# Sixteen-head attention gating a two-layer windowed-attention and MLP branch

A Trainium2 kernel in Tile, and a series of changes to it. Each change is traced through the code, then its result is given.

The kernel writes its instructions through `drive`, which resumes Python generators in the order of a modelled clock and holds each one back until the names it waits for are in `done`. One stream (`project`, `stack_all`, `maxima_all`, `attend_all`) runs full attention over 64 batch and head pairs, first computing every row maximum and then exponentiating with that maximum placed in rows 48 and 49 of `sq`. The other stream, `gen_b`, runs two layers of windowed attention and a gated MLP, and the last MLP combines its result with the attention output and `x`. TensorE's matrix products work on high and low parts of their operands, ScalarE evaluates `Exp`, and VectorE and GpSimd do the subtractions, reductions and products. Tile pools supply SBUF and PSUM slots per tag, DRAM tiles carry data between stages, and Tile generates the semaphores from the traced reads and writes.

## The inputs

The reference program's inputs, by name, type and shape:

~~~text
L0_attn_x: float32 [4, 1024, 256]
L0_attn_w_qkv: float32 [768, 256]
L0_attn_w_out: float32 [256, 256]
L0_ffn_wqkv: float32 [2, 256, 1536]
L0_ffn_q_scale: float32 [2, 64]
L0_ffn_k_scale: float32 [2, 64]
L0_ffn_wo: float32 [2, 512, 256]
L0_ffn_ln_g: float32 [2, 256]
L0_ffn_ln_b: float32 [2, 256]
L0_ffn_w1: float32 [2, 256, 1364]
L0_ffn_b1: float32 [2, 1364]
L0_ffn_w2: float32 [2, 682, 256]
L0_ffn_b2: float32 [2, 256]
~~~

## The kernel

This version passes the check below. Parts that the changes do not touch are left out, as marked.

~~~python
from contextlib import ExitStack
import concourse.bass as bass
import concourse.tile as tile
from concourse import mybir
from concourse._compat import with_exitstack
from concourse.masks import make_identity
F32 = mybir.dt.float32
F32R = mybir.dt.float32r
BF16 = mybir.dt.bfloat16
F16 = mybir.dt.float16
AF = mybir.ActivationFunctionType
ALU = mybir.AluOpType
AX = mybir.AxisListType
PSUM = bass.MemoryType.PSUM
DRAM = bass.MemoryType.DRAM
P = 128
B, N, D = 4, 1024, 256
NC = N // P
DH = 16
HALF = 8
VW = 3 * DH + 1
LAYERS = 2
HEADS, DHL = 8, 64
INNER = HEADS * DHL
HID = 682
NKT = 6
TAIL = HID - 5 * P
W1T = 11 * P
BLK = 512
EPS = 1e-5
MASKED = -1.0e30
LOG2 = 0.6931471805599453
LIFT_A = 16 * LOG2
LIFT_B = 12 * LOG2
def f32(ap):
    return ap.bitcast(F32)
def top(ap):
    return ap.bitcast(BF16).rearrange("p (n t) -> p n t", t=2)[:, :, 1]
# ... lines 39 to 55 left out
):
    nc = tc.nc
    const = ctx.enter_context(tc.tile_pool(name="const", bufs=1))
    dram = ctx.enter_context(tc.tile_pool(name="dram", bufs=1, space=DRAM))
    psM = ctx.enter_context(tc.tile_pool(name="psM", bufs=2, space=PSUM))
    psS = ctx.enter_context(tc.tile_pool(name="psS", bufs=2, space=PSUM))
    psO = ctx.enter_context(tc.tile_pool(name="psO", bufs=1, space=PSUM))
    psB = ctx.enter_context(tc.tile_pool(name="psB", bufs=3, space=PSUM))
    def bank(name):
        return psB.tile([P, 512], F32, tag="b", name=name)
    def bank_a(name):
        return psM.tile([P, 512], F32, tag="m", name=name)
    nc.scalar.preload_act_table_set("natural_log_exp_and_others")
    ident = const.tile([P, P], F32, name="ident")
    make_identity(nc, ident)
    mask = const.tile([P, 3, P], F32, name="mask")
# ... lines 72 to 81 left out
    rope_sb = const.tile([P, NC, 2, DH], F32, name="rope_sb")
    nc.sync.dma_start(rope_sb, rope)
    zrow = const.tile([1, D], F32, name="zrow")
    nc.gpsimd.memset(zrow, 0.0)
    def rows_of(name):
        return [dram.tile([1 + N, D], F32, name=f"{name}{b}") for b in range(B)]
    def pad(tiles):
        for t in tiles:
            nc.sync.dma_start(t[0:1, :], zrow)
# ... lines 91 to 93 left out
    qk_d = [dram.tile([2, 2 * P, N], F32, name=f"qk{i}") for i in range(2)]
    wa_d = dram.tile([2, 2, P, 2, 3 * P], F32, name="wa")
    z2_d = dram.tile([2, N // D, D], F32, name="z2")
    for i in range(2):
        for k in range(N // D):
            nc.sync.dma_start(z2_d[i, k : k + 1], zrow)
    o_d = [dram.tile([N, D], F32, name=f"o{b}") for b in range(B)]
    tab_d = [dram.tile([NC, P, 4, DHL], F32, name=f"tab{layer}") for layer in range(LAYERS)]
    def rsqrt(pool, v, shape, name):
        y0 = pool.tile(shape, F32, tag="rq0", name=f"{name}a")
        t = pool.tile(shape, F32, tag="rq1", name=f"{name}b")
        y = pool.tile(shape, F32, tag="rq2", name=f"{name}c")
        nc.scalar.activation(y0, v, AF.Ln)
        nc.scalar.activation(y0, y0, AF.Exp, scale=-0.5)
        nc.vector.tensor_tensor(t, y0, y0, ALU.mult)
        nc.vector.scalar_tensor_tensor(t, t, -0.5, v, ALU.mult, ALU.mult)
        nc.vector.scalar_tensor_tensor(y, t, 1.5, y0, ALU.add, ALU.mult)
        return y
    def split(hi, lo, src, lo_eng=None):
        nc.scalar.copy(hi, src)
        (lo_eng or nc.vector).tensor_tensor(lo, src, f32(hi), ALU.subtract)
    def mm3(out, ah, al, bh, bl, start, stop):
        for k, (l, r) in enumerate(((ah, bh), (ah, bl), (al, bh))):
            nc.tensor.matmul(out, lhsT=l, rhs=r, start=start and k == 0, stop=stop and k == 2)
    a1 = ctx.enter_context(tc.tile_pool(name="a1", bufs=1))
    a2 = ctx.enter_context(tc.tile_pool(name="a2", bufs=2))
    a3 = ctx.enter_context(tc.tile_pool(name="a3", bufs=3))
    a4 = ctx.enter_context(tc.tile_pool(name="a4", bufs=5))
    NSTACK = 3
    stacks = []
    for i in range(NSTACK):
        sq = a1.tile([P, N], F32R, name=f"sq{i}")
        sk = a1.tile([P, N], F32R, name=f"sk{i}")
        nc.gpsimd.memset(f32(sq), 0.0)
        nc.gpsimd.memset(f32(sk), 0.0)
        nc.gpsimd.memset(f32(sk)[32:64, :], 1.0)
        stacks.append((sq, sk))
    done = {}
    now = {"P": 0.0}
    busy = {e: [(-1.0, 0.0)] for e in "AVG"}
    banks = [0.0] * 3
    def reserve(e, at, cost):
        spans = busy[e]
        while len(spans) > 1 and spans[1][1] < now["P"] - 20.0:
            spans.pop(0)
        for k in range(len(spans)):
            begin = max(at, spans[k][1])
            if k + 1 == len(spans) or begin + cost <= spans[k + 1][0]:
                spans.insert(k + 1, (begin, begin + cost))
                return begin + cost
    def drive(*roots):
        live = [[g, "", (0.0,), late] for g, late in roots]
        while live:
            best = None
            for t in live:
                if any(n not in done for n in t[2] if isinstance(n, tuple)):
                    continue
                at = max([done[n] if isinstance(n, tuple) else n for n in t[2]] + [0.0])
                if "P" in t[1]:
                    at = max(at, now["P"])
                if "|" in t[1]:
                    at = max(at, min(banks))
                key = (max(at, now["P"]), t[3])
                if best is None or key < best[0]:
                    best = (key, at, t)
            assert best, [t[2] for t in live]
            (begin, _), at, t = best
            for part in t[1].split():
                if part == "|":
                    banks[banks.index(min(banks))] = at
                    continue
                e, cost = part[0], float(part[1:])
                if e == "D":
                    at += cost
                elif e == "P":
                    now["P"] = at + cost
                    at = now["P"] + HOP
                else:
                    at = reserve(e, at, cost) + HOP
            tc.cur_priority = FIRST + int(1e3 * (begin + BEHIND * t[3]))
            try:
                said = t[0].send(at if t[1] else None) if t[1] is not None else next(t[0])
            except StopIteration:
                live.remove(t)
                continue
            if isinstance(said, list):
                live += [[g, "", (at,), t[3]] for g in said]
                t[1], t[2] = "", (at,)
            else:
                t[1], t[2] = said[0], said[1:]
    def norm_rows(lp, b, lo, m):
        n = f"{b}_{lo}"
        xt = lp.tile([P, m, D], F32, tag="xt", name=f"xt{n}")
        nc.sync.dma_start(xt, x[b, lo : lo + m * P].rearrange("(c p) d -> p c d", p=P))
        mv = lp.tile([P, m, 2], F32, tag="mv", name=f"mv{n}")
        for k in range(m):
            st = lp.tile([P, 6], F32, tag="st", name=f"st{n}_{k}")
            nc.vector.bn_stats(st, xt[:, k, :])
            nc.vector.bn_aggr(mv[:, k, :], st)
        v = lp.tile([P, m], F32, tag="v", name=f"lv{n}")
        nc.vector.tensor_scalar(v, mv[:, :, 1], EPS, None, ALU.add)
        rs = rsqrt(lp, v, [P, m], f"lrs{n}")
        for k in range(m):
            nc.vector.tensor_scalar(
                xt[:, k, :], xt[:, k, :], mv[:, k, 0:1], rs[:, k : k + 1], ALU.subtract, ALU.mult
            )
        nc.sync.dma_start(xn_d[b][1 + lo : 1 + lo + m * P, :].rearrange("(c p) d -> p c d", p=P), xt)
        for k in range(m):
            done["normed", b, lo // P + k] = now["P"] + 5.0
    wa0 = [a1.tile([P, 2, 3 * P], F32R, tag=f"wq{i}", name=f"wq{i}0") for i in "hl"]
    with tc.tile_pool(name="ln", bufs=4) as lp:
        pad(xn_d[:1])
        ws = []
        for hh in range(2):
            ws.append(lp.tile([P, 2, 3 * P], F32, tag="ws", name=f"ws{hh}"))
            nc.sync.dma_start(ws[hh], w_qkv[hh])
        for i in range(4):
            norm_rows(lp, 0, i * 256, 2)
            if i < 2:
                if i == 0:
                    wh, wl = wa0
                else:
                    wh = lp.tile([P, 2, 3 * P], F32R, tag="wsh", name=f"wsh{i}")
                    wl = lp.tile([P, 2, 3 * P], F32R, tag="wsl", name=f"wsl{i}")
                split(wh, wl, ws[i])
                nc.sync.dma_start(wa_d[i, 0], f32(wh))
                nc.sync.dma_start(wa_d[i, 1], f32(wl))
        pad(xn_d[1:])
    proj = {}
    def project():
        for j in range(2 * B):
            b, hh = divmod(j, 2)
            if j > 1:
                yield "", ("stacked", HALF * (j - 1) - 1)
            wh, wl = wa0
            if j:
                wh, wl = [a1.tile([P, 2, 3 * P], F32R, tag=f"wq{i}", name=f"wq{i}{j}") for i in "hl"]
                nc.sync.dma_start(f32(wh), wa_d[hh, 0])
                nc.sync.dma_start(f32(wl), wa_d[hh, 1])
            w = yield "D3",
            if j > 1:
                yield "", ("attended", HALF * (j - 1) - 1)
            v = a2.tile([P, NC, HALF, VW], BF16, tag="v49", name=f"v49_{j}")
            nc.gpsimd.memset(v[:, :, :, 3 * DH : VW], 1.0)
            proj[j] = v
            h2 = DH // 2
            for c in range(NC):
                n = f"{j}_{c}"
                e = yield "D2.5", ("normed", b, c)
                xc = a2.tile([P, D], F32, tag="xc", name=f"xc{n}")
                nc.sync.dma_start(xc, xn_d[b][1 + c * P : 1 + (c + 1) * P, :])
                e = yield "P.21 A.27 V.34", e
                pt = bank_a(f"xcT{n}")[:, : 2 * P]
                for half in range(2):
                    nc.tensor.transpose(
                        pt[:, half * P : (half + 1) * P], xc[:, half * P : (half + 1) * P], ident
                    )
                th = a2.tile([P, 2 * P], F32R, tag="xch", name=f"xch{n}")
                tl = a2.tile([P, 2 * P], F32R, tag="xcl", name=f"xcl{n}")
                split(th, tl, pt)
                g = yield "P.98 V.74 A.16 V.2 A.2 G1.1", e, w
                pp = bank_a(f"pp{n}")[:, : 3 * P]
                for half in range(2):
                    s = slice(half * P, (half + 1) * P)
                    mm3(pp, th[:, s], tl[:, s], wh[:, half], wl[:, half], half == 0, half == 1)
                qk = pp[:, : 2 * P].rearrange("p (h d) -> p h d", d=DH)
                qa = a3.tile([P, 2 * P], F32, tag="qa", name=f"qa{n}")
                q3 = qa.rearrange("p (h d) -> p h d", d=DH)
                cos = rope_sb[:, c, 0, :].unsqueeze(1).to_broadcast([P, 2 * HALF, DH])
                sin = rope_sb[:, c, 1, :].unsqueeze(1).to_broadcast([P, 2 * HALF, DH])
                rot = a2.tile([P, 2 * HALF, DH], F32, tag="rot", name=f"rot{n}")
                nc.vector.tensor_tensor(q3, qk, cos, ALU.mult)
                nc.vector.tensor_tensor(rot[:, :, :h2], qk[:, :, h2:], sin[:, :, :h2], ALU.mult)
                nc.vector.tensor_tensor(rot[:, :, h2:], qk[:, :, :h2], sin[:, :, h2:], ALU.mult)
                nc.gpsimd.tensor_tensor(q3, q3, rot, ALU.add)
                pv = pp[:, 2 * P :].rearrange("p (h d) -> p h d", d=DH)
                r1 = a2.tile([P, HALF, DH], F32, tag="vr", name=f"vr{n}")
                nc.scalar.copy(v[:, c, :, :DH], pv)
                nc.vector.tensor_tensor(r1, pv, v[:, c, :, :DH], ALU.subtract)
                nc.scalar.copy(v[:, c, :, DH : 2 * DH], r1)
                nc.gpsimd.tensor_tensor(
                    v[:, c, :, 2 * DH : 3 * DH], r1, v[:, c, :, DH : 2 * DH], ALU.subtract
                )
                roped[j, c] = qa
                done["roped", j, c] = g
                if c > 0: yield from turn(j, c - 1)
            yield from turn(j, NC - 1)
            done["turned", j] = now["P"] + 4.0
    roped = {}
    def turn(j, c):
        yield "P.21 A.27 V.34", done["roped", j, c]
        qa = roped.pop((j, c))
        pt = bank_a(f"qkT{j}_{c}")[:, : 2 * P]
        for g in range(2):
            nc.tensor.transpose(pt[:, g * P : (g + 1) * P], qa[:, g * P : (g + 1) * P], ident)
        th = a2.tile([P, 2, P], F32R, tag="th", name=f"th{j}_{c}")
        tl = a2.tile([P, 2, P], F32R, tag="tl", name=f"tl{j}_{c}")
        split(th, tl, pt.rearrange("p (g t) -> p g t", g=2))
        for i, t in enumerate((th, tl)):
            nc.sync.dma_start(
                qk_d[j % 2][i, :, c * P : (c + 1) * P].rearrange("(g p) t -> p g t", p=P), f32(t)
            )
    def slot(a):
        sq, sk = stacks[a % NSTACK]
        return sq, sk
    def stack(a):
        j, h = divmod(a, HALF)
        d = qk_d[j % 2]
        sq, sk = slot(a)
        at = P * (h // 4) + DH * (h % 4)
        for dst, base, parts in ((sq, 0, (0, 0, 1)), (sk, 64, (0, 1, 0))):
            for i, part in enumerate(parts):
                nc.sync.dma_start(
                    f32(dst)[i * DH : (i + 1) * DH, :], d[part, base + at : base + at + DH, :]
                )
        nc.sync.dma_start(f32(sq)[48:50, :].rearrange("p (c d) -> p c d", d=D), z2_d)
    def maxima(a):
        sq, sk = slot(a)
        nm = a2.tile([P, NC, 2], F32, tag="nm", name=f"nm{a}")
        ends = [0.0, 0.0]
        for c in range(NC):
            for n in range(2):
                ends.append((yield "P.22 V.6", ends[-2], ("stacked", a)))
                ps = psM.tile([P, 512], F32, tag="m", name=f"mx{a}_{c}_{n}")
                nc.tensor.matmul(
                    ps, lhsT=sq[:, c * P : (c + 1) * P], rhs=sk[:, n * 512 : (n + 1) * 512],
                    start=True, stop=True,
                )
                nc.vector.tensor_reduce(nm[:, c, n : n + 1], ps, AX.X, ALU.max)
        e = yield "V.6", ends[-1]
        mx = a2.tile([P, NC], F32, tag="nx", name=f"nx{a}")
        mp = a2.tile([P, 2, NC], F32R, tag="mp", name=f"mp{a}")
        nc.vector.tensor_reduce(mx, nm, AX.X, ALU.max, negate=True)
        nc.vector.tensor_scalar(mx, mx, LIFT_A / DH**-0.5, None, ALU.add)
        nc.vector.tensor_copy(mp[:, 0, :], mx)
        nc.vector.tensor_tensor(mp[:, 1, :], mx, f32(mp)[:, 0, :], ALU.subtract)
        e = yield "P.11 A.16 D3.5", e
        pt = bank_a(f"mT{a}")[: 2 * NC, :P]
        nc.tensor.transpose(pt, f32(mp).rearrange("p i c -> p (i c)"), ident)
        mr = a2.tile([2 * NC, P], F32R, tag="mr", name=f"mr{a}")
        nc.scalar.copy(mr, pt)
        for i in range(2):
            nc.sync.dma_start(
                f32(sq)[48 + i : 49 + i, :].rearrange("o (c t) -> o c t", t=P),
                f32(mr)[i * NC : (i + 1) * NC, :],
            )
        done["maxima", a] = e
    o_t = {}
    def attend(a):
# ... lines 343 to 346 left out
        v = proj[j]
        sq, sk = slot(a)
        if a % 4 == 0:
            o_t[g] = a1.tile([P, NC, 4 * DH], F32, tag="oa", name=f"oa{g}")
        acc = psO.tile([P, 512], F32, tag="acc", name=f"acc{a}")
        av = acc[:, : NC * VW].rearrange("p (c w) -> p c w", w=VW)
        def product(kc, n, es, lo):
            for part in range(2):
                src = top(es) if part == 0 else lo
                for c in range(4):
                    nc.tensor.matmul(
                        av[:, 4 * n + c, :],
                        lhsT=src[:, c * P : (c + 1) * P],
                        rhs=v[:, kc, h, :],
                        start=(kc == 0 and n == 0 and part == 0 and c == 0),
                        stop=(kc == NC - 1 and n == 1 and part == 1 and c == 3),
                        skip_group_check=True,
                    )
        before, ends = [], [0.0, 0.0]
        for kc in range(NC):
            for n in range(2):
                ends.append((yield "P.22 A.48", ends[-2]))
                ps = psS.tile([P, 512], F32, tag="s", name=f"sc{a}_{kc}_{n}")
# ... lines 370 to 373 left out
                es = a4.tile([P, 512], F32, tag="es", name=f"es{a}_{kc}_{n}")
                nc.scalar.activation(es, ps, AF.Exp, scale=DH**-0.5)
                low[0] += SPARE[spare[0]]
                on_dve = low[0] >= 1.0
                low[0] -= on_dve
                e = yield ("V.6" if on_dve else "G1.2"), ends[-1]
                lo = a4.tile([P, 512], F16, tag="el", name=f"el{a}_{kc}_{n}")
                (nc.vector if on_dve else nc.gpsimd).tensor_tensor(lo, es, top(es), ALU.subtract)
                before.append((e, (kc, n, es, lo)))
                if len(before) > LAG:
# ... lines 384 to 390 left out
        t = a2.tile([P, NC, DH], F32, tag="ot", name=f"ot{a}")
        nc.vector.tensor_reduce(
            t, av[:, :, : 3 * DH].rearrange("p c (i d) -> p c d i", d=DH), AX.X, ALU.add
        )
        rec = a2.tile([P, NC, 1], F32, tag="orec", name=f"orec{a}")
        nc.vector.reciprocal(rec, av[:, :, 3 * DH : VW])
        at = (h % 4) * DH
        nc.vector.tensor_tensor(
            o_t[g][:, :, at : at + DH], t, rec.to_broadcast([P, NC, DH]), ALU.mult
        )
        if a % 4 == 3:
            nc.sync.dma_start(
                o_d[b][:, g % 4 * 64 : g % 4 * 64 + 64].rearrange("(c p) d -> p c d", p=P), o_t[g]
            )
            done["heads", g] = e + 2.5
        done["attended", a] = e
    low = [0.0]
    spare = [0]
    TOTAL = 2 * B * HALF
    def stack_all():
        for a in range(TOTAL):
            if a >= NSTACK:
                yield "", ("attended", a - NSTACK)
            done["stacked", a] = yield "D6", ("turned", a // HALF)
            stack(a)
    def maxima_all():
        for a in range(TOTAL):
            yield from maxima(a)
    def attend_all():
        for a in range(TOTAL):
            yield from attend(a)
    def load_split(pool, tag, hi, lo, src, name, lo_eng=None):
        n = hi.shape[1]
        for i in range(0, n, 1024):
            m = min(1024, n - i)
            st = pool.tile([P, 1024], F32, tag=tag, name=f"{name}_{i}")
            nc.sync.dma_start(st[:, :m], src[:, i : i + m])
            split(hi[:, i : i + m], lo[:, i : i + m], st[:, :m], lo_eng or nc.gpsimd)
    def attention_phase(layer):
        src = xn_d if layer == 0 else x2_d[layer - 1]
        with tc.tile_pool(name=f"bw{layer}", bufs=1) as wp, tc.tile_pool(
            name=f"b1_{layer}", bufs=1
        ) as p1, tc.tile_pool(name=f"b2_{layer}", bufs=2) as p2, tc.tile_pool(
            name=f"b3_{layer}", bufs=3
        ) as p3, tc.tile_pool(name=f"b4_{layer}", bufs=4) as p4:
            wq_h = wp.tile([P, 2, 3 * INNER], F32R, name=f"wqkvh{layer}")
            wq_l = wp.tile([P, 2, 3 * INNER], F32R, name=f"wqkvl{layer}")
            for half in range(2):
                load_split(p2, "sm", wq_h[:, half], wq_l[:, half], wqkv[layer, :, half], f"wqs{layer}_{half}", nc.gpsimd if layer else nc.vector)
            scl = wp.tile([P, 4, DHL], F32, name=f"scl{layer}")
            nc.sync.dma_start(scl.rearrange("p i d -> p (i d)"), qk_scale[layer].partition_broadcast(P))
            wo_h = wp.tile([P, 4 * D], F32R, name=f"woh{layer}")
            wo_l = wp.tile([P, 4 * D], F32R, name=f"wol{layer}")
            load_split(p2, "sm", wo_h, wo_l, wo[layer], f"wos{layer}")
            RING = 3
            k_h = wp.tile([P, 4, RING, P], F32R, name=f"kh{layer}")
            k_l = wp.tile([P, 4, RING, P], F32R, name=f"kl{layer}")
# ... lines 448 to 452 left out
            def load(i):
                b, c = todo[i]
                n = f"{layer}_{b}_{c}"
                xr = p4.tile([P, D], F32, tag="xr", name=f"xr{n}")
                nc.sync.dma_start(xr, src[b][1 + c * P : 1 + (c + 1) * P, :])
                hs = p2.tile([P, P], F32, tag="hs", name=f"hs{n}")
                nc.sync.dma_start(hs, src[b][c * P : (c + 1) * P, P:])
                tab = p2.tile([P, 4, DHL], F32, tag="tab", name=f"tab{n}")
# ... lines 461 to 467 left out
            def project_chunk(i):
# ... lines 469 to 475 left out
                th = p2.tile([P, 2 * P], F32R, tag="hth", name=f"hth{n}")
                tl = p2.tile([P, 2 * P], F32R, tag="htl", name=f"htl{n}")
# ... lines 478 to 483 left out
                ss = p2.tile([P, 2 * HEADS], F32, tag="ss", name=f"ss{n}")
                turnd = []
                vs = p4.tile([P, 3, INNER], BF16, tag="vs", name=f"vs{n}")
                for m in (1, 0, 2):
# ... lines 488 to 497 left out
                    if m == 2:
                        r1 = p2.tile([P, INNER], F32, tag="rotb", name=f"r1{n}")
# ... lines 500 to 506 left out
                    qr = p3.tile([P, HEADS, DHL], F32, tag="qr", name=f"qr{n}_{m}")
                    rot = p2.tile([P, HEADS, DHL], F32, tag="rotb", name=f"rotb{n}_{m}")
                    cos = tab[:, 2 * m, :].unsqueeze(1).to_broadcast([P, HEADS, DHL])
                    sin = tab[:, 2 * m + 1, :].unsqueeze(1).to_broadcast([P, HEADS, DHL])
                    junk = p2.tile([P, HEADS, DHL], BF16, tag="junk", name=f"junk{n}_{m}")
# ... lines 512 to 524 left out
            def norm_chunk(i):
# ... lines 526 to 537 left out
                for m, qr in turnd:
# ... lines 539 to 550 left out
                    else:
                        q_h = p2.tile([P, 4, P], F32R, tag="qh", name=f"qh{n}")
                        q_l = p2.tile([P, 4, P], F32R, tag="ql", name=f"ql{n}")
# ... lines 554 to 556 left out
            def scores(i):
# ... lines 558 to 570 left out
                nw = len(slots)
                step = slots[1] - slots[0] if nw > 1 else 1
                keys = slice(slots[0], slots[-1] + 1, step)
                mx = p2.tile([P, HEADS], F32, tag="mx", name=f"mxb{n}")
                nb = p2.tile([P, HEADS], F32, tag="nb", name=f"nb{n}")
                sc = p2.tile([P, HEADS], F32, tag="scq", name=f"scq{n}")
                den = p2.tile([P, HEADS], F32, tag="den", name=f"den{n}")
                nc.vector.tensor_scalar(sc, rn[:, :HEADS], 8.0, None, ALU.mult)
                parts = []
                for g in range(2):
                    sm = p2.tile([P, 4, nw, P], F32, tag="sm", name=f"sm{n}_{g}")
                    for r in range(2):
                        e = yield "P.64 V.64 |",
                        ps = bank(f"sb{n}_{g}_{r}").rearrange("p (k w t) -> p k w t", k=2, w=2)
                        rows = slice(DHL * r, DHL * (r + 1))
                        for k in range(2):
                            blk = 2 * g + k
                            mm3(
                                ps[:, k, :nw, :], q_h[rows, blk, :], q_l[rows, blk, :],
                                k_h[rows, blk, keys, :], k_l[rows, blk, keys, :], True, True,
                            )
                        for k in range(2):
                            h = 4 * g + 2 * k + r
                            nc.vector.tensor_tensor_reduce(
                                sm[:, 2 * k + r], ps[:, k, :nw, :], mk, 1.0, -3.0e38,
                                ALU.add, ALU.max, mx[:, h : h + 1],
                            )
                    if g == 1:
                        done["sb", layer, i] = e
                        if i:
                            yield "", ("po", layer, i - 1)
                    e = yield "V.15 A1.15 V.57 G1.96 D3.5", e
                    hs = slice(4 * g, 4 * g + 4)
                    nc.vector.tensor_tensor(nb[:, hs], mx[:, hs], sc[:, hs], ALU.mult)
                    nc.vector.tensor_scalar(nb[:, hs], nb[:, hs], -1.0, LIFT_B, ALU.mult, ALU.add)
                    for s in range(4):
                        h = 4 * g + s
                        nc.scalar.activation(
                            sm[:, s], sm[:, s], AF.Exp, bias=nb[:, h : h + 1],
                            scale=sc[:, h : h + 1], accum_out=den[:, h : h + 1],
                        )
                    flat = sm.rearrange("p s w t -> p (s w t)")
                    hi = p2.tile([P, 4 * nw * P], F16, tag="ph", name=f"ph{n}_{g}")
                    lo = p2.tile([P, 4 * nw * P], F16, tag="pl", name=f"pl{n}_{g}")
                    nc.vector.tensor_copy(hi, flat)
                    nc.gpsimd.tensor_tensor(lo, flat, hi, ALU.subtract)
                    hT = p3.tile([P, 4 * nw, P], F16, tag="pht", name=f"pht{n}_{g}")
                    lT = p3.tile([P, 4 * nw, P], F16, tag="plt", name=f"plt{n}_{g}")
                    nc.sync.dma_start_transpose(hT, hi)
                    nc.sync.dma_start_transpose(lT, lo)
                    parts.append((hT, lT))
                probs[i] = (parts, den, vv, nw)
                done["scored", layer, i] = e
            def output(i):
                b, c = todo[i]
                n = f"{layer}_{b}_{c}"
                e = done["po", layer, i] = yield "P2.2 V.6 |", ("scored", layer, i)
                xr = made[i][0]
                parts, den, vv, nw = probs.pop(i)
                rec = p2.tile([P, HEADS], F32, tag="rec", name=f"rec{n}")
                nc.vector.reciprocal(rec, den)
                po = bank(f"po{n}")
                for h in range(HEADS):
                    hT, lT = parts[h // 4]
                    cols = slice(h * DHL, (h + 1) * DHL)
                    pairs = [
                        (t[:, (h % 4) * nw + w, :], vv[w][:, j, cols])
                        for w in range(nw)
                        for t, m in ((hT, 3), (lT, 2))
                        for j in range(m)
# ... lines 641 to 645 left out
                o = p1.tile([P, HEADS, DHL], F32, tag="ob", name=f"ob{n}")
# ... lines 647 to 658 left out
                oh = p1.tile([P, 4 * P], F32R, tag="oh", name=f"oh{n}")
                ol = p1.tile([P, 4 * P], F32R, tag="ol", name=f"ol{n}")
# ... lines 661 to 671 left out
            def every(f):
                for i in range(n):
                    yield from f(i)
                    if f is output:
                        made.pop(i - 1, None)
            yield [every(scores), every(output), every(norm_chunk), every(project_chunk)]
            yield "", ("out", layer, n - 1)
    def table_after(ins):
        pre = nc.scalar.preload_act_table_set("natural_log_exp_and_others")
        tc.add_manual_dep(
            pre.ins, ins.ins.name,
            mybir.DependencyInfo(mybir.DependencyClass.NoSync, mybir.DependencyReason.DATA),
            reason="order",
        )
    def mlp_phase(layer):
        src, dst = x1_d[layer], x2_d[layer]
        with tc.tile_pool(name=f"mw{layer}", bufs=1) as wp, tc.tile_pool(
            name=f"m1_{layer}", bufs=1
        ) as p1, tc.tile_pool(name=f"m2_{layer}", bufs=2) as p2:
            w1_h = wp.tile([P, 2, W1T], F32R, name=f"w1h{layer}")
            w1_l = wp.tile([P, 2, W1T], F32R, name=f"w1l{layer}")
            vec = wp.tile([P, 2, 2], F32, name=f"vec{layer}")
            nc.sync.dma_start(vec, vecs[layer])
            b1_sb = wp.tile([P, 11], F32, name=f"b1_{layer}")
            nc.sync.dma_start(b1_sb, b1[layer])
            pb = bank(f"pb{layer}")[:, :16]
            st = p1.tile([P, 2, W1T], F32, tag="ge", name=f"w1st{layer}")
# ... lines 699 to 714 left out
            w2_h = wp.tile([P, NKT * D], F32R, name=f"w2h{layer}")
            w2_l = wp.tile([P, NKT * D], F32R, name=f"w2l{layer}")
            load_split(p1, "ge", w2_h, w2_l, w2[layer], f"w2s{layer}")
            if layer == LAYERS - 1:
                wout_h = wp.tile([P, 2 * D], F32R, name="wouth")
                wout_l = wp.tile([P, 2 * D], F32R, name="woutl")
# ... lines 721 to 725 left out
            def norm(b, i):
                n = f"{layer}_{b}_{i}"
                lo = i * BLK
                ht = p2.tile([P, 4, D], F32, tag="ht", name=f"ht{n}")
# ... lines 730 to 735 left out
                mv = p2.tile([P, 4, 2], F32, tag="mv", name=f"mv{n}")
                for k in range(4):
                    st = p2.tile([P, 6], F32, tag="st", name=f"st{n}_{k}")
                    nc.vector.bn_stats(st, ht[:, k, :])
                    nc.vector.bn_aggr(mv[:, k, :], st)
                v = p2.tile([P, 4], F32, tag="v", name=f"vv{n}")
# ... lines 742 to 749 left out
                dh = p2.tile([P, 2, BLK], F32R, tag="dh", name=f"dh{n}")
                dl = p2.tile([P, 2, BLK], F32R, tag="dl", name=f"dl{n}")
# ... lines 752 to 761 left out
            def block(b, i):
# ... lines 763 to 765 left out
                def up(t):
                    ps = bank(f"up{n}_{t}")
                    m = P if t < 10 else 64 + TAIL
                    for half in range(2):
                        w = slice(t * P, t * P + m)
                        mm3(ps[:m], w1_h[:, half, w], w1_l[:, half, w], dh[:, half], dl[:, half],
                            half == 0, half == 1)
                    return ps
                xr = p2.tile([P, 4, D], F32, tag="xr", name=f"xm{n}")
# ... lines 775 to 777 left out
                ge = p1.tile([P, NKT, BLK], F32, tag="ge", name=f"ge{n}")
                nc.gpsimd.memset(ge[32:64, 5, :], 0.0)
                nc.gpsimd.memset(ge[64:, 5, :], 0.0)
                for kt in (5, 0, 1, 2, 3, 4):
# ... lines 782 to 787 left out
                    if kt == 5:
                        ta = p1.tile([P, BLK], F32, tag="ta", name=f"ta{n}")
# ... lines 790 to 792 left out
                hh = p1.tile([P, NKT, BLK], F32R, tag="hh", name=f"hh{n}")
                hl = p1.tile([P, NKT, BLK], F32R, tag="hl", name=f"hl{n}")
                g = e
                for kt in (5, 0, 1, 2, 3, 4):
                    e = yield ("V.6 A.52 G1.2" if kt == 5 else "P1.28 V.66 | A.52 G1.2"), g
                    m = P if kt < 5 else TAIL
                    if kt == 5:
                        nc.gpsimd.memset(ge[64:96, kt, :], 1.0)
                        nc.vector.tensor_tensor(ge[:m, kt, :], ta[:m], ge[:m, kt, :], ALU.mult)
                    else:
                        nc.vector.scalar_tensor_tensor(
                            ge[:, kt, :], up(kt), b1_sb[:, kt : kt + 1], ge[:, kt, :],
                            ALU.add, ALU.mult,
                        )
                    split(hh[:, kt, :], hl[:, kt, :], ge[:, kt, :], nc.gpsimd)
                done["up", layer, b, i] = e
                for k in range(4):
                    d = yield "P2.0 V.34 |", e
                    ps = bank(f"y{n}_{k}")[:, :D]
                    for kt in range(NKT):
                        s, w = slice(k * P, (k + 1) * P), slice(kt * D, (kt + 1) * D)
                        mm3(ps, hh[:, kt, s], hl[:, kt, s], w2_h[:, w], w2_l[:, w], kt == 0, kt == NKT - 1)
                    nc.vector.tensor_tensor(xr[:, k, :], ps, xr[:, k, :], ALU.add)
                if layer < LAYERS - 1:
                    nc.sync.dma_start(
                        dst[b][1 + i * BLK : 1 + (i + 1) * BLK, :].rearrange("(c p) d -> p c d", p=P), xr
                    )
                    return
                for k in range(4):
                    yield "", ("heads", 4 * b + k)
                rows = slice(i * BLK, (i + 1) * BLK)
                xt = p1.tile([P, 4, D], F32, tag="fx", name=f"fx{n}")
                nc.sync.dma_start(xt, x[b, rows].rearrange("(c p) d -> p c d", p=P))
                ot = p1.tile([P, 4, D], F32, tag="fo", name=f"fo{n}")
                nc.sync.dma_start(ot, o_d[b][rows, :].rearrange("(c p) d -> p c d", p=P))
                table_after(nc.scalar.activation(xr, xr, AF.Silu))
                for k in range(4):
                    e = yield "P.21 A.27 V.34 |", d
                    pt = bank(f"foT{n}_{k}")[:, : 2 * P]
                    for half in range(2):
                        s = slice(half * P, (half + 1) * P)
                        nc.tensor.transpose(pt[:, s], ot[:, k, s], ident)
                    th = p2.tile([P, 2 * P], F32R, tag="fth", name=f"fth{n}_{k}")
                    tl = p2.tile([P, 2 * P], F32R, tag="ftl", name=f"ftl{n}_{k}")
                    split(th, tl, pt)
                    yield "P.64 V.34 | G.7", e
                    ps = bank(f"fs{n}_{k}")[:, :D]
                    for half in range(2):
                        s, w = slice(half * P, (half + 1) * P), slice(half * D, (half + 1) * D)
                        mm3(ps, th[:, s], tl[:, s], wout_h[:, w], wout_l[:, w], half == 0, half == 1)
                    nc.vector.tensor_tensor(xr[:, k, :], ps, xr[:, k, :], ALU.mult)
                    nc.gpsimd.tensor_tensor(xt[:, k, :], xt[:, k, :], xr[:, k, :], ALU.add)
                nc.sync.dma_start(out[b, rows].rearrange("(c p) d -> p c d", p=P), xt)
            todo = [(b, i) for b in range(B) for i in range(N // BLK)]
            items = {}
            def norms():
                for k, (b, i) in enumerate(todo):
                    if k > 1:
                        yield "", ("up", layer, *todo[k - 2])
                    yield from norm(b, i)
            def blocks():
                for b, i in todo:
                    yield from block(b, i)
                done["phase", layer] = now["P"]
            yield [norms(), blocks()]
            yield "", ("phase", layer)
    def gen_b():
        for layer in range(LAYERS):
            yield from attention_phase(layer)
            yield from mlp_phase(layer)
    drive(*[(g, 0) for g in (attend_all(), maxima_all(), stack_all(), project())], (gen_b(), 1))
HOP = 0.2
LAG = 4
BEHIND = 300.0
FIRST = 100000
SPARE = (0.08, 0.25)
def _rope_table():
    import numpy as np
    half = DH // 2
    inv = (1.0 / np.float32(10000.0) ** (np.arange(half, dtype=np.float32) / np.float32(half))).astype(np.float32)
    ang = np.arange(N, dtype=np.float32)[:, None] * inv[None, :]
    cos, sin = np.cos(ang), np.sin(ang)
    t = np.stack([np.concatenate([cos, cos], 1), np.concatenate([-sin, sin], 1)], 1)
    return np.ascontiguousarray(t.reshape(NC, P, 2, DH).transpose(1, 0, 2, 3).astype(np.float32))
def _xpos_table():
    import numpy as np
# ... lines 879 to 881 left out
    t = np.arange(N, dtype=f)
    ang = t[:, None] * inv[None, :]
    base = ((idx + f(0.4 * DHL)) / f(1.4 * DHL)).astype(f)
    power = (t - f(N // 2)) / f(P // 2)
    scale = base[None, :] ** power[:, None]
    cos, sin = np.cos(ang), np.sin(ang)
    parts = []
    for s in (scale, f(1.0) / scale):
        c, d = cos * s, sin * s
        parts.append(np.stack([np.concatenate([c, c], 1), np.concatenate([-d, d], 1)], 1))
    tab = np.stack(parts, 1)
    return np.ascontiguousarray(tab.reshape(NC, P, 4 * DHL).astype(f))
def kernel(**inputs):
# ... lines 895 to 897 left out
    a = {k: np.asarray(v) for k, v in inputs.items()}
    def rows(w):
        layers, k, m = w.shape
        return w.reshape(layers, k // P, P, m).transpose(0, 2, 1, 3)
    def up(v):
        p, g = v[..., :HID], v[..., HID:]
        last = np.zeros(v.shape[:-1] + (P,), v.dtype)
        last[..., :TAIL] = p[..., 5 * P :]
        last[..., 64 : 64 + TAIL] = g[..., 5 * P :]
        return np.concatenate([p[..., : 5 * P], g[..., : 5 * P], last], -1)
# ... lines 908 to 938 left out
    for name, v in arrays.items():
        v = np.ascontiguousarray(v)
        given[f"in_{name}"] = v
        args.append(nc.dram_tensor(f"in_{name}", v.shape, mybir.dt.from_np(v.dtype), kind="ExternalInput").ap())
    args.append(nc.dram_tensor("out_0", (B, N, D), F32, kind="ExternalOutput").ap())
# ... lines 944 to 948 left out
~~~

## The check

Each version is built for the chip and then run in the instruction-level simulator with its race detector on. The run must end, and the outputs must be finite and agree with the reference within bounds. A version can fail by a data race (a PSUM bank conflict among them), a semaphore race, a deadlock, NaN or inf, wrong values, a read of memory that it has not written, or a refusal by the build. The simulator fills memory that was never written with NaN and refuses most reads of bytes that still belong to an earlier tile. Tile gives a tile its slot at its first write; tiles of one tag take their slots in the order in which the code first writes them, while other ready work may be reordered; a deadlock over slots is found when the kernel is built.

## Change 1, to the kernel above

~~~diff
--- before.py
+++ after.py
@@ -28,7 +28,7 @@
 W1T = 11 * P
 BLK = 512
 EPS = 1e-5
-MASKED = -1.0e30
+MASKED = -1.0e25
 LOG2 = 0.6931471805599453
 LIFT_A = 16 * LOG2
 LIFT_B = 12 * LOG2
@@ -105,9 +105,15 @@
         y = pool.tile(shape, F32, tag="rq2", name=f"{name}c")
         nc.scalar.activation(y0, v, AF.Ln)
         nc.scalar.activation(y0, y0, AF.Exp, scale=-0.5)
-        nc.vector.tensor_tensor(t, y0, y0, ALU.mult)
-        nc.vector.scalar_tensor_tensor(t, t, -0.5, v, ALU.mult, ALU.mult)
-        nc.vector.scalar_tensor_tensor(y, t, 1.5, y0, ALU.add, ALU.mult)
+        nc.scalar.square(t, y0)
+        if shape[1] < 8:
+            for k in range(shape[1]):
+                c = slice(k, k + 1)
+                nc.vector.tensor_scalar(t[:, c], t[:, c], v[:, c], -0.5, ALU.mult, ALU.mult)
+                nc.vector.tensor_scalar(y[:, c], t[:, c], 1.5, y0[:, c], ALU.add, ALU.mult)
+        else:
+            nc.vector.scalar_tensor_tensor(t, t, -0.5, v, ALU.mult, ALU.mult)
+            nc.vector.scalar_tensor_tensor(y, t, 1.5, y0, ALU.add, ALU.mult)
         return y
     def split(hi, lo, src, lo_eng=None):
         nc.scalar.copy(hi, src)
@@ -321,14 +327,15 @@
                 )
                 nc.vector.tensor_reduce(nm[:, c, n : n + 1], ps, AX.X, ALU.max)
         e = yield "V.6", ends[-1]
-        mx = a2.tile([P, NC], F32, tag="nx", name=f"nx{a}")
+        mt = bank_a(f"mT{a}")
+        mx = mt[:, 2 * P : 2 * P + NC]
         mp = a2.tile([P, 2, NC], F32R, tag="mp", name=f"mp{a}")
         nc.vector.tensor_reduce(mx, nm, AX.X, ALU.max, negate=True)
         nc.vector.tensor_scalar(mx, mx, LIFT_A / DH**-0.5, None, ALU.add)
         nc.vector.tensor_copy(mp[:, 0, :], mx)
         nc.vector.tensor_tensor(mp[:, 1, :], mx, f32(mp)[:, 0, :], ALU.subtract)
         e = yield "P.11 A.16 D3.5", e
-        pt = bank_a(f"mT{a}")[: 2 * NC, :P]
+        pt = mt[: 2 * NC, :P]
         nc.tensor.transpose(pt, f32(mp).rearrange("p i c -> p (i c)"), ident)
         mr = a2.tile([2 * NC, P], F32R, tag="mr", name=f"mr{a}")
         nc.scalar.copy(mr, pt)
@@ -395,7 +402,7 @@
         rec = a2.tile([P, NC, 1], F32, tag="orec", name=f"orec{a}")
         nc.vector.reciprocal(rec, av[:, :, 3 * DH : VW])
         at = (h % 4) * DH
-        nc.vector.tensor_tensor(
+        nc.gpsimd.tensor_tensor(
             o_t[g][:, :, at : at + DH], t, rec.to_broadcast([P, NC, DH]), ALU.mult
         )
         if a % 4 == 3:
@@ -592,27 +599,26 @@
                         for k in range(2):
                             h = 4 * g + 2 * k + r
                             nc.vector.tensor_tensor_reduce(
-                                sm[:, 2 * k + r], ps[:, k, :nw, :], mk, 1.0, -3.0e38,
+                                sm[:, 2 * k + r], ps[:, k, :nw, :], mk, sc[:, h : h + 1], -3.0e38,
                                 ALU.add, ALU.max, mx[:, h : h + 1],
                             )
                     if g == 1:
                         done["sb", layer, i] = e
                         if i:
                             yield "", ("po", layer, i - 1)
-                    e = yield "V.15 A1.15 V.57 G1.96 D3.5", e
+                    e = yield "V.15 A1.15 A.93 G1.96 D3.5", e
                     hs = slice(4 * g, 4 * g + 4)
-                    nc.vector.tensor_tensor(nb[:, hs], mx[:, hs], sc[:, hs], ALU.mult)
-                    nc.vector.tensor_scalar(nb[:, hs], nb[:, hs], -1.0, LIFT_B, ALU.mult, ALU.add)
+                    nc.vector.tensor_scalar(nb[:, hs], mx[:, hs], -1.0, LIFT_B, ALU.mult, ALU.add)
                     for s in range(4):
                         h = 4 * g + s
                         nc.scalar.activation(
                             sm[:, s], sm[:, s], AF.Exp, bias=nb[:, h : h + 1],
-                            scale=sc[:, h : h + 1], accum_out=den[:, h : h + 1],
+                            accum_out=den[:, h : h + 1],
                         )
                     flat = sm.rearrange("p s w t -> p (s w t)")
                     hi = p2.tile([P, 4 * nw * P], F16, tag="ph", name=f"ph{n}_{g}")
                     lo = p2.tile([P, 4 * nw * P], F16, tag="pl", name=f"pl{n}_{g}")
-                    nc.vector.tensor_copy(hi, flat)
+                    nc.scalar.copy(hi, flat)
                     nc.gpsimd.tensor_tensor(lo, flat, hi, ALU.subtract)
                     hT = p3.tile([P, 4 * nw, P], F16, tag="pht", name=f"pht{n}_{g}")
                     lT = p3.tile([P, 4 * nw, P], F16, tag="plt", name=f"plt{n}_{g}")
@@ -865,7 +871,7 @@
 LAG = 4
 BEHIND = 300.0
 FIRST = 100000
-SPARE = (0.08, 0.25)
+SPARE = (0, 0.25)
 def _rope_table():
     import numpy as np
     half = DH // 2
~~~

The change applies `sc` in `tensor_tensor_reduce` rather than in `nb` and the `Exp`, keeps `mx` of `maxima` in PSUM, reworks `rsqrt`, moves some work between engines, and alters `MASKED` and `SPARE`. Two things are to be checked: whether `sm`, `mx` and `nb` carry `sc` exactly once when `Exp` reads them, and whether `psM` slots keep turning over while `mt` is held across the yield.

`sc` is written before the loop over `g`. `tensor_tensor_reduce` takes `sc[:, h : h + 1]` where `1.0` stood, so `sm` is (`ps` + `mk`) times `sc`, and `mx` is the maximum of those products. `nb` is `LIFT_B` minus `mx`, and `Exp` adds it to `sm` with no `scale`. All three carry `sc` once. The peak exponent is `LIFT_B`, whose exponential, 4096, fits F16. A mask of -1.0e25 leaves a factor of 3e13 before `-3.0e38`.

`psM` has 2 slots. `mt` takes one at the `tensor_reduce` into columns 256 to 263 and keeps it until `nc.scalar.copy(mr, pt)`. `maxima_all` runs one head at a time, so one `mt` is held at once. Every other printed `bank_a` or `psM.tile` bank is filled and drained between two yields, so the second slot turns over. The transpose into `mt` needs only the constant `ident` and `mp`, whose writes are the last reads of `mx`.

The product moved to GpSimd reads `t` and `rec`, both in SBUF. The `rsqrt` columns evaluate the same formula.

Verdict: it passes the check.

Result: the version passed the check.

## Change 2, to the kernel above

~~~diff
--- before.py
+++ after.py
@@ -306,7 +306,8 @@
                 nc.sync.dma_start(
                     f32(dst)[i * DH : (i + 1) * DH, :], d[part, base + at : base + at + DH, :]
                 )
-        nc.sync.dma_start(f32(sq)[48:50, :].rearrange("p (c d) -> p c d", d=D), z2_d)
+        if a >= NSTACK:
+            nc.sync.dma_start(f32(sq)[48:50, :].rearrange("p (c d) -> p c d", d=D), z2_d)
     def maxima(a):
         sq, sk = slot(a)
         nm = a2.tile([P, NC, 2], F32, tag="nm", name=f"nm{a}")
@@ -321,7 +322,8 @@
                 )
                 nc.vector.tensor_reduce(nm[:, c, n : n + 1], ps, AX.X, ALU.max)
         e = yield "V.6", ends[-1]
-        mx = a2.tile([P, NC], F32, tag="nx", name=f"nx{a}")
+        mt = bank_a(f"mT{a}")
+        mx = mt[:, 2 * P : 2 * P + NC]
         mp = a2.tile([P, 2, NC], F32R, tag="mp", name=f"mp{a}")
         nc.vector.tensor_reduce(mx, nm, AX.X, ALU.max, negate=True)
         nc.vector.tensor_scalar(mx, mx, LIFT_A / DH**-0.5, None, ALU.add)
~~~

The change skips the `z2_d` load into `sq` for the first `NSTACK` heads and puts `mx` of `maxima` in a `psM` bank named `mT`, beside the later `pt` bank of that name. Two things are to be checked: whether rows 48:50 of each `sq` hold zeros at the first `maxima` matmuls, and whether `mt` and the bank of `pt` can both get `psM` slots without conflict.

`nc.gpsimd.memset(f32(sq), 0.0)` fills all 128 rows of the three `sq` tiles. `stack(a)` writes rows 0 to 47 of `sq`, in three DMAs of `DH` rows. Heads 0, 1 and 2 take stacks 0, 1 and 2, each for the first time. The other printed writer of rows 48:50 is the DMA from `mr`, traced at the end of `maxima(a)`, after that head's 16 matmuls. Those matmuls therefore read the memset's zeros. From `a` = 3 the guard is true, and `z2_d` clears what head `a - NSTACK` left.

`mt` is a tile of tag `m` that gets its slot at the `tensor_reduce` into columns 256 to 263. Its last read is the `tensor_tensor` into `mp[:, 1, :]`, before the yield, so its release waits for nothing that `pt` does. The bank of `pt` is a second tile of that tag, first written by the transpose, which reads the finished `mp`. Slots go by tag, so the repeated name joins nothing. The writes to `mx` are F32, which the Trainium skill's page "PSUM — Partial Sum Buffer" allows VectorE.

Verdict: it passes the check.

Result: the version passed the check.

## Change 3, on top of change 1

~~~diff
--- before.py
+++ after.py
@@ -613,7 +613,7 @@
                         h = 4 * g + s
                         nc.scalar.activation(
                             sm[:, s], sm[:, s], AF.Exp, bias=nb[:, h : h + 1],
-                            accum_out=den[:, h : h + 1],
+                            scale=sc[:, h : h + 1], accum_out=den[:, h : h + 1],
                         )
                     flat = sm.rearrange("p s w t -> p (s w t)")
                     hi = p2.tile([P, 4 * nw * P], F16, tag="ph", name=f"ph{n}_{g}")
~~~

The change passes `scale=sc[:, h : h + 1]` to the `Exp` activation in `scores`. Two things are to be checked: whether `sm`, as `tensor_tensor_reduce` leaves it, still needs the factor `sc` when `Exp` reads it, and whether the bias `nb`, built from `mx`, is on the same scale as the product that `Exp` adds it to.

In the version it starts from, `tensor_tensor_reduce` takes `sc[:, h : h + 1]` as its scale, so for a raw score s it leaves `sc` times s in `sm[:, 2 * k + r]`. `Exp` computes its function of scale times input plus bias. With the new argument, for the same head `h`, the input becomes `sc` squared times s. `sm` needed no further factor.

`mx` is the maximum of the once-scaled scores, and `nb` is `LIFT_B` minus `mx`. The product inside `Exp` is scaled twice, so the row's peak exponent is (`sc` - 1) times `mx` plus `LIFT_B`. That offset is one number per row and head and is common to `hi`, `lo` and `den`. Where `sc` is below 1 and `mx` is positive it is negative, which takes `hi` away from the F16 limit, and the normalisation removes it.

The spacing of the exponents is not removed. Two keys whose raw scores differ by d get the weight ratio exp(`sc`·`sc`·d) where the softmax asks for exp(`sc`·d). `sc` is 8.0 times `rn` and differs by row and head. The wrong weights pass through `hT` and `lT` into `po`, and on to `out`.

Verdict: it gives wrong values.

Result: the version gave wrong values.

~~~text
output 0 (4, 1024, 256): relative error 6.384e-01 (under 2e-2 is asked for); farthest at (0, 3, 10): 160.74551391601562 for 1211.3651123046875
~~~

## Change 4, on top of change 1

~~~diff
--- before.py
+++ after.py
@@ -599,7 +599,7 @@
                         for k in range(2):
                             h = 4 * g + 2 * k + r
                             nc.vector.tensor_tensor_reduce(
-                                sm[:, 2 * k + r], ps[:, k, :nw, :], mk, sc[:, h : h + 1], -3.0e38,
+                                sm[:, 2 * k + r], ps[:, k, :nw, :], mk, 1.0, -3.0e38,
                                 ALU.add, ALU.max, mx[:, h : h + 1],
                             )
                     if g == 1:
~~~

The change replaces the scale `sc[:, h : h + 1]` of `tensor_tensor_reduce` in `scores` with `1.0`. Two things are to be checked: whether the factor `sc` still reaches the scores in `sm` before or inside the `Exp` activation, and whether `nb`, computed from `mx`, is on the scale that the softmax of the reference requires.

In the version it starts from, the scale argument of `tensor_tensor_reduce` is the one place where `sc` meets the scores. `nb` is formed by one `tensor_scalar` from `mx` alone, and `Exp` has `bias` and `accum_out` but no `scale`. With `1.0` in that argument, `sm` holds `ps` plus `mk` unscaled. The line `nc.vector.tensor_scalar(sc, rn[:, :HEADS], 8.0, None, ALU.mult)` still writes `sc`, but no printed line multiplies by it any more. The factor does not arrive.

`mx` is now the maximum of raw scores and `nb` is `LIFT_B` minus it. Bias and scores agree with each other: each row peaks at `LIFT_B`, the largest entry of `hi` is 4096, and everything stays finite. The scale is nevertheless not that of the reference. Two keys whose raw scores differ by d get the weight ratio exp(d) where the softmax asks for exp(`sc`·d).

Dividing by `den` removes a common factor in a row, not a missing multiplier in the exponent. The weights in `hT` and `lT` are wrong, and so are `po` and `out`.

Verdict: it gives wrong values.

Result: the version gave wrong values.

~~~text
output 0 (4, 1024, 256): relative error 1.664e+00 (under 2e-2 is asked for); farthest at (0, 856, 188): 1830.261474609375 for 149.43255615234375
~~~
